# A change to a kernel

A Trainium2 kernel in raw Bass. Each change is traced through the code before it is run; then its result is given, and at the end why.

## The inputs

From the reference program:

~~~python
kernel_name = 'mk_adaln_d1_jaxref_r8_b8d599'
~~~

The reference program's inputs, by name, type and shape:

~~~text
L0_attn_x: float32 [8, 1024, 128]
L0_attn_Wr: float32 [128, 128]
L0_attn_Wk: float32 [128, 128]
L0_attn_Wv: float32 [128, 128]
L0_attn_Ww: float32 [128, 128]
L0_attn_Wo: float32 [128, 128]
L0_ffn_shared_gate: float32 [256, 128]
L0_ffn_shared_up: float32 [256, 128]
L0_ffn_shared_down: float32 [128, 256]
L0_ffn_gate_w: float32 [8, 128, 256]
L0_ffn_up_w: float32 [8, 128, 256]
L0_ffn_down_w: float32 [8, 256, 128]
L0_ffn_router_w: float32 [8, 128]
L0_ffn_routing_bias: float32 [8]
L0_c: float32 [8, 128]
L0_wmod: float32 [128, 768]
~~~

## The kernel

This version passes the check below. Parts that the changes do not touch are left out, as marked.

~~~python
from contextlib import ExitStack
import concourse.bass as bass
from concourse import mybir
ALU = mybir.AluOpType
ACT = mybir.ActivationFunctionType
F32 = mybir.dt.float32
BF16 = mybir.dt.bfloat16
I32 = mybir.dt.int32
U32 = mybir.dt.uint32
AX_X = mybir.AxisListType.X
P = 128
def need(engine, semaphore, count):
    if isinstance(count, int) and count <= 0:
        return
    engine.wait_ge(semaphore, count)
def wait_apart(engine, semaphore, count, met):
    if not isinstance(count, int):
        count = engine.to_reg(count)
    engine.wait_ge(met, 1)
    engine.wait_ge(semaphore, count)
def landed(k, slot, ring, each=16):
    return (each // ring) * k + (each - (each // ring) * slot)
def build(nc, x, Wr, Wk, Wv, Ww, Wo, shared_gate, shared_up, shared_down, gate_w, up_w, down_w,
          router_w, routing_bias, c, wmod, out):
    NB, T, D = x.shape
    NH = 16
    HD = D // NH
    E, _, I = gate_w.shape
    M = I // P
    K = 2
    NT = T // P
    CH = 512
    NC = T // CH
    TC = CH // P
    TOKENS = NB * T
    CAP = TOKENS
    BODY = 4
    TILES = -(-(TOKENS * K // P + E - 1) // BODY) * BODY
    SPARE_TILES = TILES - TOKENS * K // P
    SPARE0 = E * CAP
    TRASH0 = SPARE0 + SPARE_TILES * P
    ROWS = TRASH0 + E * P
    W = 132
    YPAD0 = TOKENS * K
    YROWS = YPAD0 + E * P + SPARE_TILES * P
    LN_EPS = 1e-5
    RMS_EPS = 1.1920928955078125e-07
    with ExitStack() as ctx:
        def sb(name, shape, dt=F32):
            return ctx.enter_context(nc.sbuf_tensor(name, shape, dt))
        def sem(name):
            return ctx.enter_context(nc.semaphore(name))
        bank = [ctx.enter_context(nc.psum_tensor(f"bank{i}", [P, 512], F32)) for i in range(8)]
        expert_rows = nc.dram_tensor("expert_rows", (ROWS, W), F32).ap()
        result_rows = nc.dram_tensor("result_rows", (YROWS, D), F32).ap()
        mod_rows = nc.dram_tensor("mod_rows", (NB, 4 * D), F32).ap()
        ident = sb("ident", [P, P])
        head_ones = sb("head_ones", [P, P])
        before = sb("before", [P, P], BF16)
# ... lines 60 to 63 left out
        iota_i = sb("iota_i", [P, 256], I32)
# ... lines 65 to 68 left out
        lane = sb("lane", [P, 1])
        pad_dest = sb("pad_dest", [P, E])
        trash_row = sb("trash_row", [P, E])
# ... lines 72 to 85 left out
        WE = 2 * I + M * D
        Wexp = sb("Wexp", [P, E * WE])
# ... lines 88 to 103 left out
        wsig = sb("wsig", [P, T])
        ksT = sb("ksT", [P, T])
        stateT = sb("stateT", [P, T])
        outT = sb("outT", [P, T])
# ... lines 108 to 139 left out
        guT = sb("guT", [P, M, T])
        counts = sb("counts", [P, E])
        tmpf = sb("tmpf", [P, E])
        tmpi = sb("tmpi", [P, E], I32)
        tilesi = sb("tilesi", [P, E], I32)
        tilesf = sb("tilesf", [P, E])
        modi = sb("modi", [P, E], I32)
        modf = sb("modf", [P, E])
        ends = sb("ends", [P, E])
        skip = sb("skip", [P, E])
        ones_e = sb("ones_e", [P, E])
        padr = sb("padr", [P, E])
        padv = sb("padv", [P, E])
        padd = sb("padd", [P, E])
        pad_slot = sb("pad_slot", [P, E], I32)
        pad_rows = sb("pad_rows", [P, E, W])
        spare_rows = sb("spare_rows", [P, SPARE_TILES, W])
        tile_iota = sb("tile_iota", [1, TILES])
# ... lines 158 to 160 left out
        tab_g = sb("tab_g", [1, 2, TILES])
        tab = sb("tab", [1, 2 * TILES], I32)
        XR = 4
        xt = [sb(f"xt{i}", [P, W]) for i in range(XR)]
        meta = [sb(f"meta{i}", [P, 2]) for i in range(XR)]
        xT = [sb(f"xT{i}", [P, P]) for i in range(2)]
        sge = [sb(f"sge{i}", [P, I]) for i in range(2)]
        pe_in = [sb(f"gu{i}", [P, I]) for i in range(2)]
        guTe = [sb(f"guTe{i}", [P, I]) for i in range(2)]
        ye = [sb(f"ye{i}", [P, D]) for i in range(XR)]
# ... lines 171 to 174 left out
        S = {}
        for name in (
# ... lines 177 to 188 left out
            "table_step", "table_ready", "spare_ready", "spare_stored", "pad_ready", "pads_scattered",
            "xtT_ready", "xT_done", "gate_up_ready", "silu_done", "meta_done", "gu_done", "guT_psum", "guT_done",
# ... lines 191 to 196 left out
        xt_loaded = [sem(f"xt_loaded{i}") for i in range(XR)]
        y_scattered = [sem(f"y_scattered{i}") for i in range(XR)]
# ... lines 199 to 204 left out
        def mod_at(b, which):
            return mod_row[:, bass.ds((b * 4 + which) * D, D)]
        def resid_tiles(b, t, n):
            return res_v[:, bass.ds((b * NT + t) * D, n * D)]
# ... lines 209 to 213 left out
        SS, LG, PO, CN = 0, 8, 8 + NT * E, 8 + 2 * NT * E
        block = ctx.enter_context(nc.Block())
        def pipeline(eng, step):
            step(-1, 1, True, False, False)
            step(0, 0, True, True, False)
            step(1, 1, True, True, True)
            with eng.Fori(2, NB - 3, 2) as b:
                step(b, 0, True, True, True)
                step(b + 1, 1, True, True, True)
            step(NB - 2, 0, True, True, True)
            step(NB - 1, 1, False, True, True)
            step(NB, 0, False, False, True)
        @block.sync
        def _(sp):
# ... lines 228 to 244 left out
            for e in range(E):
                wg = Wexp[:, e * WE:(e + 1) * WE]
                sp.dma_start(wg[:, 0:I], gate_w[e]).then_inc(S["expert_w_loaded"], 16)
                sp.dma_start(wg[:, I:2 * I], up_w[e]).then_inc(S["expert_w_loaded"], 16)
                sp.dma_start(wg[:, 2 * I:WE].rearrange("p (m h) -> p m h", m=M),
                             down_w[e].rearrange("(m p) h -> p m h", p=P)).then_inc(S["expert_w_loaded"], 16)
            sp.wait_ge(S["spare_ready"], 1)
            sp.dma_start(expert_rows[SPARE0:TRASH0, :].rearrange("(n p) w -> p n w", p=P), spare_rows[:])\
                .then_inc(S["spare_stored"], 16)
            def load_x(b, par):
                sp.wait_ge(S["x1_ready"], b - 1)
                sp.dma_start(xb[par][:], x_v[:, bass.ds(b * NT, NT), :]).then_inc(x_loaded[par], 16)
            with sp.Fori(2, NB - 1, 2) as b:
                load_x(b, 0)
                load_x(b + 1, 1)
            def load_tile(j, r):
                first = sp.value_load(tab[0:1, bass.ds(TILES + j, 1)], min_val=0, max_val=SPARE0 + (SPARE_TILES - 1) * P)
                need(sp, S["xtT_ready"], j - XR + 1)
                need(sp, S["meta_done"], j - XR + 1)
                sp.dma_start(xt[r][:], expert_rows[bass.ds(first, P), :]).then_inc(xt_loaded[r], 16)
            sp.wait_ge(S["table_ready"], 1)
            for i in range(2):
                sp.wait_ge(rows_scattered[i], 16 * NT * K * NB // 2)
            sp.wait_ge(S["pads_scattered"], 16 * E)
            sp.wait_ge(S["spare_stored"], 16)
            for j in range(XR):
                load_tile(j, j)
# ... lines 272 to 274 left out
            def load_y(n, r):
                need(sp, S["y_sum"], n - 1)
                sp.dma_start(yb[r], y_v[:, bass.ds(n * TC, TC), :, :]).then_inc(yb_loaded[r], 16)
            def store(n, r):
                sp.wait_ge(S["fin_ready"], n + 1)
                sp.dma_start(out_v[:, bass.ds(n * TC, TC), :], fin[r]).then_inc(out_stored[r], 16)
            for r in range(XR):
                sp.wait_ge(y_scattered[r], 16 * TILES // XR)
# ... lines 283 to 293 left out
        def _(pool):
            pool.memset(ident[:], 0.0).then_inc(S["pool_const"], 1)
            pool.memset(head_ones[:], 1.0).then_inc(S["pool_const"], 1)
            pool.memset(before[:], 1.0).then_inc(S["pool_const"], 1)
            pool.memset(ones_bf[:], 1.0).then_inc(S["pool_const"], 1)
            pool.memset(ones_col[:], 1.0).then_inc(S["pool_const"], 1)
            pool.memset(minus_half[:], -0.5).then_inc(S["pool_const"], 1)
            pool.memset(pad_rows[:], 0.0).then_inc(S["pool_const"], 1)
            pool.memset(spare_rows[:], 0.0).then_inc(S["pool_const"], 1)
            for i in range(2):
                pool.memset(rows[i][:, :, :, D:W], 0.0).then_inc(S["pool_const"], 1)
# ... lines 305 to 320 left out
            iotas = [
                (iota_i[:, 0:E], [[1, E]], 0, 0),
                (iota_i[:, E:2 * E], [[CAP, E]], 0, 0),
                (iota_i[:, 2 * E:2 * E + NT * K], [[K * P, NT], [1, K]], 0, K),
                (iota_i[:, 32:33], [[1, 1]], 0, 1),
                (iota_i[:, 40:40 + E], [[P, E]], YPAD0, 1),
                (iota_i[:, 48:48 + E], [[P, E]], TRASH0, 1),
                (iota_i[:, 56:56 + SPARE_TILES], [[P, SPARE_TILES]], YPAD0 + E * P, 1),
                (iota_i[0:1, 64:64 + TILES], [[1, TILES]], 0, 0),
            ]
            for o, pattern, base, cm in iotas:
                pool.iota(o, pattern=pattern, base=base, channel_multiplier=cm).then_inc(S["iota_done"], 1)
            def power(out_, in_, ready, b, done):
                pool.wait_ge(ready, b + 1)
                pool.tensor_tensor(out_[:], in_[:], minus_half[:], ALU.pow).then_inc(done, 1)
            def scatter(b, par, columns):
                for q in columns:
                    pool.indirect_dma_start(
                        expert_rows, bass.IndirectOffsetOnAxis(ap=slots[:, q:q + 1], axis=0),
                        rows[par][:, q % NT, q // NT, :], None).then_inc(rows_scattered[par], 16)
            def step(b, par, front, middle, back):
                if front:
                    power(rstd1, var1, S["var1_ready"], b + 1, S["rstd1_ready"])
                if middle:
                    power(rstd3, var3, S["var3_ready"], b, S["rstd3_ready"])
                if back:
                    wait_apart(pool, S["slots_ready"], b, S["pool_const"])
                    pool.wait_ge(S["rows2_ready"], b)
                    pool.wait_ge(S["meta_ready"], b)
                    scatter(b - 1, 1 - par, range(0, 4))
                if middle:
                    power(rstd2, var2, S["var2_ready"], b, S["rstd2_ready"])
                if back:
                    scatter(b - 1, 1 - par, range(4, NT * K))
            pipeline(pool, step)
            pool.wait_ge(S["pad_ready"], 1)
            for e in range(E):
                pool.indirect_dma_start(
                    expert_rows, bass.IndirectOffsetOnAxis(ap=pad_slot[:, e:e + 1], axis=0),
                    pad_rows[:, e, :], None).then_inc(S["pads_scattered"], 16)
            def put(j, r):
                wait_apart(pool, S["y_done"], j + 1, S["pool_const"])
                pool.indirect_dma_start(
                    result_rows, bass.IndirectOffsetOnAxis(ap=meta[r][:, 0:1].bitcast(I32), axis=0),
                    ye[r][:], None).then_inc(y_scattered[r], 16)
# ... lines 366 to 369 left out
        def _(pe):
# ... lines 371 to 379 left out
            pe.wait_ge(S["csilu_ready"], 1)
            pe.transpose(bank[2][:, 0:NB], csilu[:], ident[0:NB, 0:NB]).then_inc(S["setup_psum"], 1)
            pe.wait_ge(S["setup_copied"], 2)
            half = 3 * D
# ... lines 384 to 395 left out
            def step(b, par, front, middle, back):
# ... lines 397 to 472 left out
                if middle:
                    pe.wait_ge(S["h2_ready"], g + 1)
                    for n in range(NC):
                        if n == 0:
                            pe.wait_ge(S["h1T_ready"], NC * (g + 2) if front else NC * NB)
                        else:
                            pe.wait_ge(S["h2T_ready"], NC * g + n)
# ... lines 480 to 490 left out
            bx = [bank[0], bank[1]]
            bgu = [bank[2], bank[3]]
            bp = [bank[6], bank[7]]
            by = [bank[4], bank[5]]
            def turn(j, r):
                pe.wait_ge(xt_loaded[r], landed(j, r, XR))
                pe.transpose(bx[r % 2][:, 0:P], xt[r][:, 0:P], ident[:]).then_inc(S["xtT_ready"], 1)
            def gate_up(j, r, e):
                pe.wait_ge(S["xT_done"], j + 1)
                pe.matmul(bgu[r % 2][:], xT[r % 2][:], Wexp[:, bass.ds(e, 2 * I)], start=True, stop=True)\
                    .then_inc(S["gate_up_ready"], 1)
            def turn_gu(j, r):
                pe.wait_ge(S["gu_done"], j + 1)
                for m in range(M):
                    if m == M - 1:
                        need(pe, S["y_done"], j - 2)
                    last = pe.transpose(bp[r % 2][:, m * P:(m + 1) * P], pe_in[r % 2][:, m * P:(m + 1) * P], ident[:])
                last.then_inc(S["guT_psum"], 1)
            def down(j, r, e):
                pe.wait_ge(S["guT_done"], j + 1)
                for m in range(M):
                    last = pe.matmul(by[r % 2][:, 0:D], guTe[r % 2][:, m * P:(m + 1) * P],
                                     Wexp[:, bass.ds(e + (2 * I + m * D), D)], start=(m == 0), stop=(m == M - 1))
                last.then_inc(S["y_psum"], 1)
            def experts_of(j, n):
                return list(nc.values_load_multi_w_load_instructions(
                    tab[0:1, bass.ds(j, n)], engines=[mybir.EngineType.PE], min_val=0, max_val=(E - 1) * WE,
                    skip_runtime_bounds_check_because="the table's values are clamped")[1])
            pe.wait_ge(S["base_ready"], NB * NC)
            pe.wait_ge(S["h2T_ready"], NB * NC)
            pe.wait_ge(S["pos_done"], NB)
            pe.wait_ge(S["expert_w_loaded"], 16 * 3 * E)
            pe.wait_ge(S["table_ready"], 1)
            e = experts_of(0, BODY + 2)
            turn(0, 0)
            turn(1, 1)
            gate_up(0, 0, e[0])
            turn(2, 2)
            gate_up(1, 1, e[1])
            turn_gu(0, 0)
            def step_e(j, r, e_prev, e_next, turns=True, gates=True):
                if turns:
                    turn(j + 2, (r + 2) % BODY)
                if gates:
                    gate_up(j + 1, (r + 1) % BODY, e_next)
                turn_gu(j, r)
                down(j - 1, (r - 1) % BODY, e_prev)
            for j in range(1, BODY + 1):
                step_e(j, j % BODY, e[j - 1], e[j + 1])
            with pe.Fori(BODY + 1, TILES - 2 - BODY, BODY) as j:
                e = experts_of(j - 1, BODY)
                ahead = experts_of(j + (BODY - 1), 2)
                e = e + ahead
                for q in range(BODY):
                    step_e(j + q, (1 + q) % BODY, e[q], e[q + 2])
            e = experts_of(TILES - BODY, BODY)
            for j in range(TILES - 3, TILES):
                q = j - (TILES - BODY)
                step_e(j, j % BODY, e[q - 1], e[q + 1] if j + 1 < TILES else None,
                       turns=j + 2 < TILES, gates=j + 1 < TILES)
            down(TILES - 1, (TILES - 1) % BODY, e[BODY - 1])
        @block.scalar
        def _(act):
            act.wait_ge(S["mod_w_loaded"], 32)
            act.activation(csilu[:], craw[:], ACT.Silu).then_inc(S["csilu_ready"], 1)
            def step(b, par, front, middle, back):
                f, g, h = b + 1, b, b - 1
                if back:
                    for q in range(NC * M):
                        act.wait_ge(S["gate_ready"], 4 * h + q + 1)
                        need(act, S["gu_ready"], 4 * h)
                        act.activation(sg[:, q, :], b_gate[q % 2][:], ACT.Silu).then_inc(S["silu_ready"], 1)
                if front:
                    act.wait_ge(S["col_ready"], f + 1)
                    for n in range(NC):
                        act.wait_ge(S["xT_ready"], NC * f + n + 1)
                        need(act, S["v_ready"], NC * f)
                        act.activation(h1T[:, n * CH:(n + 1) * CH], b_T[:], ACT.Identity, bias=cur_col[:, 0:1],
                                       scale=cur_col[:, 1:2]).then_inc(S["h1T_ready"], 1)
                    need(act, S["out_ready"], NC * f)
                    for n in range(NC):
                        at = slice(n * CH, (n + 1) * CH)
                        act.wait_ge(S["r_ready"], NC * f + n + 1)
                        act.activation(rT[:, at], b_proj[0][:], ACT.Sigmoid).then_inc(S["r_done"], 1)
                        act.wait_ge(S["w_ready"], NC * f + n + 1)
                        act.activation(wsig[:, at], b_proj[1][:], ACT.Sigmoid).then_inc(S["w_done"], 1)
                        act.wait_ge(S["ks_ready"], NC * f + n + 1)
                        act.activation(ksT[:, at], b_proj[0][:], ACT.Copy).then_inc(S["ks_done"], 1)
                    for n in range(NC):
                        at = slice(n * CH, (n + 1) * CH)
                        act.wait_ge(S["out_ready"], NC * f + n + 1)
                        need(act, S["ss_ready"], f)
                        act.activation(sqT[:, at], outT[:, at], ACT.Square).then_inc(S["sq_ready"], 1)
                if middle:
                    act.wait_ge(S["h2_ready"], g + 1)
                    act.activation(rows[par][:, :, 1, 0:D], rows[par][:, :, 0, 0:D], ACT.Copy).then_inc(S["rows2_ready"], 1)
                    need(act, S["up_ready"], 4 * (g - 1) if isinstance(g, int) else 4 * g - 4)
                    for n in range(NC):
                        act.wait_ge(S["h2xT_ready"], NC * g + n + 1)
                        act.activation(h2T[par][:, n * CH:(n + 1) * CH], b_T[:], ACT.Copy).then_inc(S["h2T_ready"], 1)
                    act.wait_ge(S["logits_ready"], g + 1)
                    act.activation(probs[:], logits[:], ACT.Sigmoid).then_inc(S["probs_ready"], 1)
            pipeline(act, step)
            def copy_x(j, r):
                act.wait_ge(S["xtT_ready"], j + 1)
                act.activation(xT[r % 2][:], bank[r % 2][:, 0:P], ACT.Copy).then_inc(S["xT_done"], 1)
            def silu(j, r):
                act.wait_ge(S["gate_up_ready"], j + 1)
                act.activation(sge[r % 2][:], bank[2 + r % 2][:, 0:I], ACT.Silu).then_inc(S["silu_done"], 1)
            copy_x(0, 0)
            copy_x(1, 1)
            silu(0, 0)
            copy_x(2, 2)
            silu(1, 1)
            for j in range(1, BODY + 1):
                copy_x(j + 2, (j + 2) % BODY)
                silu(j + 1, (j + 1) % BODY)
            with act.Fori(BODY + 1, TILES - 2 - BODY, BODY) as j:
                for q in range(BODY):
                    copy_x(j + (q + 2), (1 + q + 2) % BODY)
                    silu(j + (q + 1), (1 + q + 1) % BODY)
            copy_x(TILES - 1, (TILES - 1) % BODY)
            silu(TILES - 2, (TILES - 2) % BODY)
            silu(TILES - 1, (TILES - 1) % BODY)
        @block.vector
        def _(dve):
            dve.wait_ge(S["iota_done"], 8)
# ... lines 618 to 621 left out
            dve.tensor_copy(lane[:], iota_i[:, 32:33])
            dve.tensor_copy(pad_dest[:], iota_i[:, 40:40 + E])
            dve.tensor_copy(trash_row[:], iota_i[:, 48:48 + E])
            dve.wait_ge(S["pool_const"], 12)
            dve.tensor_copy(spare_rows[:, :, D:D + 1].bitcast(I32).rearrange("p t o -> p (t o)"),
                            iota_i[:, 56:56 + SPARE_TILES]).then_inc(S["spare_ready"], 1)
            dve.tensor_copy(pad_rows[:, :, D:D + 1].bitcast(I32).rearrange("p t o -> p (t o)"), iota_i[:, 40:40 + E])
            dve.tensor_copy(tile_iota[:], iota_i[0:1, 64:64 + TILES]).then_inc(S["dve_const"], 1)
            dve.wait_ge(S["dve_const"], 1)
            dve.wait_ge(S["setup_psum"], 1)
            for i, w in enumerate((WrT, WvT, WwT, WoT)):
# ... lines 633 to 659 left out
            def scattered(b, par):
                batch = 16 * K * NT
                return (batch // 2) * b - (batch // 2) * par
            def norm_stats(src, stats, mv, var, count, s_stats, s_mv, s_var):
                for t in range(NT):
                    last = dve.bn_stats(stats[:, t, :], src(t))
                last.then_inc(s_stats, 1)
                wait_apart(dve, s_stats, count, S["dve_const"])
                for t in range(NT):
                    last = dve.bn_aggr(mv[:, t, :], stats[:, t, :])
                last.then_inc(s_mv, 1)
                dve.wait_ge(s_mv, count)
                dve.tensor_scalar(var[:], mv[:, :, 1], LN_EPS, None, ALU.add).then_inc(s_var, 1)
            def step(b, par, front, middle, back):
                f, g, h = b + 1, b, b - 1
                def mult(q):
                    n, m = q // M, q % M
                    dve.wait_ge(S["up_ready"], 4 * h + q + 1)
                    dve.wait_ge(S["silu_ready"], 4 * h + q + 1)
                    if q == 0:
                        need(dve, S["down_ready"], NC * h)
                    dve.tensor_tensor(guT[:, m, n * CH:(n + 1) * CH], sg[:, q, :], b_up[q % 2][:], ALU.mult)\
                        .then_inc(S["gu_ready"], 1)
# ... lines 683 to 781 left out
                if middle:
# ... lines 783 to 805 left out
                    dve.tensor_tensor(rows[par][:, :, :, D + 1], top[:, :, 0:K],
                                      rden[:].unsqueeze(2).to_broadcast([P, NT, K]), ALU.mult)
                    dve.tensor_copy(rows[par][:, :, :, D].bitcast(I32), dest_next[:]).then_inc(S["meta_ready"], 1)
                    dve.wait_ge(S["onehot_done"], g + 1)
                    need(dve, S["pos_ready"], g)
# ... lines 811 to 815 left out
                    dve.wait_ge(S["picks_sum_done"], g + 1)
                    dve.tensor_tensor(picks_before[:], picks_sum[:], picks[:], ALU.subtract).then_inc(S["picks_ready"], 1)
                    dve.wait_ge(S["meta_ready"], g + 1)
                    dve.tensor_scalar(dest_next[:], dest_next[:], float(K * T), None, ALU.add)
            pipeline(dve, step)
            count = [0]
            def then(instruction):
                count[0] += 1
                instruction.then_inc(S["table_step"], 1)
                dve.wait_ge(S["table_step"], count[0])
            then(dve.tensor_tensor(counts[:], tmpf[:], region_rows[:], ALU.subtract))
            then(dve.tensor_scalar(tmpi[:], counts[:], float(P - 1), None, ALU.add))
            then(dve.tensor_scalar(tilesi[:], tmpi[:], 7, None, ALU.arith_shift_right))
            then(dve.tensor_copy(tilesf[:], tilesi[:]))
            then(dve.tensor_tensor_scan(ends[:], ones_e[:], tilesf[:], 0.0, ALU.mult, ALU.add))
            then(dve.tensor_scalar(skip[:], tilesf[:], -1.0, float(CAP // P), ALU.mult, ALU.add))
# ... lines 832 to 838 left out
            dve.tensor_scalar(tab[:, TILES:2 * TILES], tab_g[:, 1, :], float(P), None, ALU.mult)
            dve.tensor_scalar(tab[:, 0:TILES], tab_f[:, 0, :], float(E - 1), float(WE), ALU.min, ALU.mult).then_inc(S["table_ready"], 1)
            then(dve.tensor_copy(tmpi[:], counts[:]))
            then(dve.tensor_scalar(modi[:], tmpi[:], P - 1, None, ALU.bitwise_and))
            then(dve.tensor_copy(modf[:], modi[:]))
            then(dve.tensor_scalar(padv[:], modf[:], lane[:, 0:1], float(P), ALU.add, ALU.is_lt))
            then(dve.scalar_tensor_tensor(out=padd[:], in0=modf[:], scalar=0.0, in1=padv[:], op0=ALU.is_gt, op1=ALU.mult))
            then(dve.tensor_scalar(padr[:], tmpf[:], lane[:, 0:1], None, ALU.add))
            then(dve.tensor_tensor(padr[:], padr[:], trash_row[:], ALU.subtract))
            then(dve.tensor_tensor(padr[:], padr[:], padd[:], ALU.mult))
            dve.tensor_tensor(pad_slot[:], padr[:], trash_row[:], ALU.add).then_inc(S["pad_ready"], 1)
            def mult_e(j, r):
                dve.wait_ge(S["silu_done"], j + 1)
                dve.tensor_tensor(pe_in[r % 2][:], sge[r % 2][:], bank[2 + r % 2][:, I:2 * I], ALU.mult)\
                    .then_inc(S["gu_done"], 1)
            def copy_gu(j, r):
                dve.wait_ge(S["guT_psum"], j + 1)
                dve.tensor_copy(guTe[r % 2][:], bank[6 + r % 2][:, 0:I]).then_inc(S["guT_done"], 1)
            def copy_meta(j, r):
                dve.wait_ge(xt_loaded[r], landed(j, r, XR))
                need(dve, y_scattered[r], (16 // XR) * j - (16 // XR) * r)
                dve.tensor_copy(meta[r][:], xt[r][:, D:D + 2]).then_inc(S["meta_done"], 1)
            def scale_y(j, r):
                dve.wait_ge(S["y_psum"], j + 1)
                dve.wait_ge(S["meta_done"], j + 1)
                dve.tensor_scalar(ye[r][:], bank[4 + r % 2][:, 0:D], meta[r][:, 1:2], None, ALU.mult)\
                    .then_inc(S["y_done"], 1)
            copy_meta(0, 0)
            mult_e(0, 0)
            copy_meta(1, 1)
            mult_e(1, 1)
            copy_gu(0, 0)
            def step_e(j, r, gates=True):
                if gates:
                    copy_meta(j + 1, (r + 1) % BODY)
                    mult_e(j + 1, (r + 1) % BODY)
                copy_gu(j, r)
                scale_y(j - 1, (r - 1) % BODY)
            for j in range(1, BODY + 1):
                step_e(j, j % BODY)
            with dve.Fori(BODY + 1, TILES - 2 - BODY, BODY) as j:
                for q in range(BODY):
                    step_e(j + q, (1 + q) % BODY)
            for j in range(TILES - 3, TILES):
                step_e(j, j % BODY, gates=j + 1 < TILES)
            scale_y(TILES - 1, (TILES - 1) % BODY)
            def combine(b, n, r, i):
                dve.wait_ge(yb_loaded[r], 16 * (b + 1))
                dve.tensor_tensor(acc[r], yb[r][:, :, 0, :], yb[r][:, :, 1, :], ALU.add).then_inc(S["y_sum"], 1)
                dve.wait_ge(S["y_sum"], i + 1)
                dve.tensor_tensor(acc[r], acc[r], mod_at(b, 3).unsqueeze(1).to_broadcast([P, TC, D]), ALU.mult)\
                    .then_inc(S["y_gated"], 1)
                dve.wait_ge(S["y_gated"], i + 1)
                need(dve, out_stored[r], 16 * b)
                dve.tensor_tensor(fin[r].rearrange("p t d -> p (t d)"), acc[r].rearrange("p t d -> p (t d)"),
                                  resid_tiles(b, n * TC, TC), ALU.add).then_inc(S["fin_ready"], 1)
            for n in range(NC):
                combine(0, n, n, n)
# ... lines 897 to 899 left out
_INS = ["L0_attn_x", "L0_attn_Wr", "L0_attn_Wk", "L0_attn_Wv", "L0_attn_Ww", "L0_attn_Wo", "L0_ffn_shared_gate",
        "L0_ffn_shared_up", "L0_ffn_shared_down", "L0_ffn_gate_w", "L0_ffn_up_w", "L0_ffn_down_w",
        "L0_ffn_router_w", "L0_ffn_routing_bias", "L0_c", "L0_wmod"]
def kernel(**inputs):
# ... lines 904 to 908 left out
    for name in _INS:
        a = np.ascontiguousarray(inputs[name])
        arrays[f"in_{name}"] = a
        args.append(nc.dram_tensor(f"in_{name}", a.shape, mybir.dt.from_np(a.dtype), kind="ExternalInput").ap())
    out = nc.dram_tensor("out_0", inputs["L0_attn_x"].shape, F32, kind="ExternalOutput").ap()
# ... lines 914 to 917 left out
~~~

## The check

Each version is built for the chip and then run in the instruction-level simulator with its race detector on. The run must end, and the outputs must be finite and agree with the reference within bounds. A version can fail by a data race, a semaphore race, a deadlock, NaN or inf, wrong values, a read of memory that it has not written, or a refusal by the build. The simulator fills memory that was never written with NaN and refuses most reads of bytes that still belong to an earlier tile.

## Change 1, to the kernel above

~~~diff
--- before.py
+++ after.py
@@ -33,16 +33,17 @@
     NC = T // CH
     TC = CH // P
     TOKENS = NB * T
-    CAP = TOKENS
+    TR = 2 * P
+    HB = TR // P
+    REGION = TOKENS + TR
     BODY = 4
-    TILES = -(-(TOKENS * K // P + E - 1) // BODY) * BODY
-    SPARE_TILES = TILES - TOKENS * K // P
-    SPARE0 = E * CAP
-    TRASH0 = SPARE0 + SPARE_TILES * P
-    ROWS = TRASH0 + E * P
+    TILES = -(-(TOKENS * K // TR + E - 1) // BODY) * BODY
+    SPARE_TILES = TILES - TOKENS * K // TR
+    SPARE0 = E * REGION
+    ROWS = SPARE0 + SPARE_TILES * TR
     W = 132
     YPAD0 = TOKENS * K
-    YROWS = YPAD0 + E * P + SPARE_TILES * P
+    YROWS = YPAD0 + (E + SPARE_TILES) * TR
     LN_EPS = 1e-5
     RMS_EPS = 1.1920928955078125e-07
     with ExitStack() as ctx:
@@ -66,9 +67,6 @@
         region_rows = sb("region_rows", [P, E])
         running = sb("running", [P, E])
         dest_next = sb("dest_next", [P, NT, K])
-        lane = sb("lane", [P, 1])
-        pad_dest = sb("pad_dest", [P, E])
-        trash_row = sb("trash_row", [P, E])
         rraw = sb("rraw", [E, P])
         craw = sb("craw", [NB, D])
         bias_row = sb("bias_row", [P, E])
@@ -143,31 +141,26 @@
         tmpi = sb("tmpi", [P, E], I32)
         tilesi = sb("tilesi", [P, E], I32)
         tilesf = sb("tilesf", [P, E])
-        modi = sb("modi", [P, E], I32)
-        modf = sb("modf", [P, E])
         ends = sb("ends", [P, E])
         skip = sb("skip", [P, E])
         ones_e = sb("ones_e", [P, E])
-        padr = sb("padr", [P, E])
-        padv = sb("padv", [P, E])
-        padd = sb("padd", [P, E])
-        pad_slot = sb("pad_slot", [P, E], I32)
-        pad_rows = sb("pad_rows", [P, E, W])
-        spare_rows = sb("spare_rows", [P, SPARE_TILES, W])
+        pad_rows = sb("pad_rows", [P, E, HB, W])
+        spare_rows = sb("spare_rows", [P, SPARE_TILES * HB, W])
         tile_iota = sb("tile_iota", [1, TILES])
         passed = guT[0:1].rearrange("a m n -> a (m n)")[:, 0:TILES * E].rearrange("a (j e) -> a j e", e=E)
         passed_skip = sg[0:1].rearrange("a m n -> a (m n)")[:, 0:TILES * E].rearrange("a (j e) -> a j e", e=E)
         tab_f = sb("tab_f", [1, 2, TILES])
         tab_g = sb("tab_g", [1, 2, TILES])
-        tab = sb("tab", [1, 2 * TILES], I32)
+        tab = sb("tab", [1, 2 * TILES + E], I32)
         XR = 4
-        xt = [sb(f"xt{i}", [P, W]) for i in range(XR)]
-        meta = [sb(f"meta{i}", [P, 2]) for i in range(XR)]
-        xT = [sb(f"xT{i}", [P, P]) for i in range(2)]
-        sge = [sb(f"sge{i}", [P, I]) for i in range(2)]
-        pe_in = [sb(f"gu{i}", [P, I]) for i in range(2)]
-        guTe = [sb(f"guTe{i}", [P, I]) for i in range(2)]
-        ye = [sb(f"ye{i}", [P, D]) for i in range(XR)]
+        xt = [sb(f"xt{i}", [P, HB, W]) for i in range(XR)]
+        meta = [sb(f"meta{i}", [P, HB, 2]) for i in range(XR)]
+        halves = lambda a: [a[:, 0:CH], a[:, CH:2 * CH]]
+        xT = [ksT[:, i * TR:(i + 1) * TR] for i in range(2)]
+        wc = halves(wsig)
+        sge = halves(outT)
+        guTe = [guT[:, 0, i * M * TR:(i + 1) * M * TR].rearrange("p (m t) -> p m t", m=M) for i in range(2)]
+        ye = [stateT[:, i * TR:(i + 1) * TR].rearrange("p (n d) -> p n d", n=HB) for i in range(XR)]
         yb = [rows[i][:].rearrange("p t k w -> p (t k w)")[:, 0:CH * K].rearrange("p (t k d) -> p t k d", k=K, d=D)
               for i in range(2)]
         acc = [h1T[:, i * CH:(i + 1) * CH].rearrange("p (t d) -> p t d", d=D) for i in range(2)]
@@ -186,8 +179,8 @@
             "picks_done", "picks_sum_done", "picks_ready", "den_done", "rden_done", "meta_ready",
             "pos_ready", "pos_done", "prod_done", "slotf_done", "slots_ready",
             "gate_ready", "up_ready", "silu_ready", "gu_ready", "sd_scaled", "down_ready", "base_ready",
-            "table_step", "table_ready", "spare_ready", "spare_stored", "pad_ready", "pads_scattered",
-            "xtT_ready", "xT_done", "gate_up_ready", "silu_done", "meta_done", "gu_done", "guT_psum", "guT_done",
+            "table_step", "ends_ready", "table_ready", "spare_ready", "spare_stored", "pads_stored",
+            "xtT_ready", "xT_done", "wc_done", "e_gate_ready", "e_up_ready", "silu_done", "meta_done", "gu_done",
             "y_psum", "y_done",
             "y_sum", "y_gated", "fin_ready",
         ):
@@ -212,6 +205,13 @@
         b_gate = [bank[6], bank[2]]
         b_up = [bank[7], bank[3]]
         SS, LG, PO, CN = 0, 8, 8 + NT * E, 8 + 2 * NT * E
+        e_x = [bank[0], bank[1]]
+        e_gate, e_up = [bank[2], bank[3]], [bank[4], bank[5]]
+        e_y = [bank[6], bank[7]]
+        def weights_of(j, engine):
+            return nc.values_load_multi_w_load_instructions(
+                tab[0:1, bass.ds(j, 1)], engines=[engine], min_val=0, max_val=(E - 1) * WE,
+                skip_runtime_bounds_check_because="the table's values are clamped")[1][0]
         block = ctx.enter_context(nc.Block())
         def pipeline(eng, step):
             step(-1, 1, True, False, False)
@@ -249,7 +249,7 @@
                 sp.dma_start(wg[:, 2 * I:WE].rearrange("p (m h) -> p m h", m=M),
                              down_w[e].rearrange("(m p) h -> p m h", p=P)).then_inc(S["expert_w_loaded"], 16)
             sp.wait_ge(S["spare_ready"], 1)
-            sp.dma_start(expert_rows[SPARE0:TRASH0, :].rearrange("(n p) w -> p n w", p=P), spare_rows[:])\
+            sp.dma_start(expert_rows[SPARE0:ROWS, :].rearrange("(n p) w -> p n w", p=P), spare_rows[:])\
                 .then_inc(S["spare_stored"], 16)
             def load_x(b, par):
                 sp.wait_ge(S["x1_ready"], b - 1)
@@ -258,14 +258,20 @@
                 load_x(b, 0)
                 load_x(b + 1, 1)
             def load_tile(j, r):
-                first = sp.value_load(tab[0:1, bass.ds(TILES + j, 1)], min_val=0, max_val=SPARE0 + (SPARE_TILES - 1) * P)
+                first = sp.value_load(tab[0:1, bass.ds(TILES + j, 1)], min_val=0, max_val=SPARE0 + (SPARE_TILES - 1) * TR)
                 need(sp, S["xtT_ready"], j - XR + 1)
                 need(sp, S["meta_done"], j - XR + 1)
-                sp.dma_start(xt[r][:], expert_rows[bass.ds(first, P), :]).then_inc(xt_loaded[r], 16)
+                sp.dma_start(xt[r][:], expert_rows[bass.ds(first, TR), :].rearrange("(p n) w -> p n w", n=HB)).then_inc(xt_loaded[r], 16)
+            sp.wait_ge(S["ends_ready"], 1)
+            for e in range(E):
+                end = sp.value_load(tab[0:1, 2 * TILES + e:2 * TILES + e + 1], min_val=e * REGION,
+                                    max_val=e * REGION + TOKENS)
+                sp.dma_start(expert_rows[bass.ds(end, TR), :].rearrange("(p n) w -> p n w", n=HB), pad_rows[:, e])\
+                    .then_inc(S["pads_stored"], 16)
             sp.wait_ge(S["table_ready"], 1)
             for i in range(2):
                 sp.wait_ge(rows_scattered[i], 16 * NT * K * NB // 2)
-            sp.wait_ge(S["pads_scattered"], 16 * E)
+            sp.wait_ge(S["pads_stored"], 16 * E)
             sp.wait_ge(S["spare_stored"], 16)
             for j in range(XR):
                 load_tile(j, j)
@@ -279,7 +285,7 @@
                 sp.wait_ge(S["fin_ready"], n + 1)
                 sp.dma_start(out_v[:, bass.ds(n * TC, TC), :], fin[r]).then_inc(out_stored[r], 16)
             for r in range(XR):
-                sp.wait_ge(y_scattered[r], 16 * TILES // XR)
+                sp.wait_ge(y_scattered[r], 16 * HB * TILES // XR)
             load_y(0, 0)
             load_y(1, 1)
             with sp.Fori(0, NB * NC - 3, 2) as n:
@@ -320,13 +326,11 @@
                                pattern=[[HD, NH], [0, HD]], channel_multiplier=-1).then_inc(S["ident_ready"], 1)
             iotas = [
                 (iota_i[:, 0:E], [[1, E]], 0, 0),
-                (iota_i[:, E:2 * E], [[CAP, E]], 0, 0),
+                (iota_i[:, E:2 * E], [[REGION, E]], 0, 0),
                 (iota_i[:, 2 * E:2 * E + NT * K], [[K * P, NT], [1, K]], 0, K),
-                (iota_i[:, 32:33], [[1, 1]], 0, 1),
-                (iota_i[:, 40:40 + E], [[P, E]], YPAD0, 1),
-                (iota_i[:, 48:48 + E], [[P, E]], TRASH0, 1),
-                (iota_i[:, 56:56 + SPARE_TILES], [[P, SPARE_TILES]], YPAD0 + E * P, 1),
-                (iota_i[0:1, 64:64 + TILES], [[1, TILES]], 0, 0),
+                (iota_i[:, 32:32 + E * HB], [[P, E * HB]], YPAD0, 1),
+                (iota_i[:, 64:64 + SPARE_TILES * HB], [[P, SPARE_TILES * HB]], YPAD0 + E * TR, 1),
+                (iota_i[0:1, 96:96 + TILES], [[1, TILES]], 0, 0),
             ]
             for o, pattern, base, cm in iotas:
                 pool.iota(o, pattern=pattern, base=base, channel_multiplier=cm).then_inc(S["iota_done"], 1)
@@ -353,16 +357,12 @@
                 if back:
                     scatter(b - 1, 1 - par, range(4, NT * K))
             pipeline(pool, step)
-            pool.wait_ge(S["pad_ready"], 1)
-            for e in range(E):
-                pool.indirect_dma_start(
-                    expert_rows, bass.IndirectOffsetOnAxis(ap=pad_slot[:, e:e + 1], axis=0),
-                    pad_rows[:, e, :], None).then_inc(S["pads_scattered"], 16)
             def put(j, r):
                 wait_apart(pool, S["y_done"], j + 1, S["pool_const"])
-                pool.indirect_dma_start(
-                    result_rows, bass.IndirectOffsetOnAxis(ap=meta[r][:, 0:1].bitcast(I32), axis=0),
-                    ye[r][:], None).then_inc(y_scattered[r], 16)
+                for i in range(HB):
+                    pool.indirect_dma_start(
+                        result_rows, bass.IndirectOffsetOnAxis(ap=meta[r][:, i, 0:1].bitcast(I32), axis=0),
+                        ye[r][:, i, :], None).then_inc(y_scattered[r], 16)
             with pool.Fori(0, TILES - BODY + 1, BODY) as j:
                 for r in range(BODY):
                     put(j + r, r)
@@ -488,67 +488,51 @@
                                          RwT[:], start=True, stop=True)
                     last.then_inc(S["logits_psum"], 1)
             pipeline(pe, step)
-            bx = [bank[0], bank[1]]
-            bgu = [bank[2], bank[3]]
-            bp = [bank[6], bank[7]]
-            by = [bank[4], bank[5]]
             def turn(j, r):
                 pe.wait_ge(xt_loaded[r], landed(j, r, XR))
-                pe.transpose(bx[r % 2][:, 0:P], xt[r][:, 0:P], ident[:]).then_inc(S["xtT_ready"], 1)
-            def gate_up(j, r, e):
+                for i in range(HB):
+                    if i == HB - 1:
+                        need(pe, S["wc_done"], j)
+                    last = pe.transpose(e_x[r % 2][:, i * P:(i + 1) * P], xt[r][:, i, 0:D], ident[:])
+                last.then_inc(S["xtT_ready"], 1)
+            def gate_up(j, r):
                 pe.wait_ge(S["xT_done"], j + 1)
-                pe.matmul(bgu[r % 2][:], xT[r % 2][:], Wexp[:, bass.ds(e, 2 * I)], start=True, stop=True)\
-                    .then_inc(S["gate_up_ready"], 1)
-            def turn_gu(j, r):
+                for banks, at, done in ((e_gate, 0, "e_gate_ready"), (e_up, I, "e_up_ready")):
+                    for m in range(M):
+                        if at and m == M - 1:
+                            need(pe, S["y_done"], j - 2)
+                        last = pe.matmul(banks[r % 2][:, m * TR:(m + 1) * TR],
+                                         wc[r % 2][:, at + m * P:at + (m + 1) * P], xT[r % 2], start=True, stop=True)
+                    last.then_inc(S[done], 1)
+            def down(j, r, e):
                 pe.wait_ge(S["gu_done"], j + 1)
-                for m in range(M):
-                    if m == M - 1:
-                        need(pe, S["y_done"], j - 2)
-                    last = pe.transpose(bp[r % 2][:, m * P:(m + 1) * P], pe_in[r % 2][:, m * P:(m + 1) * P], ident[:])
-                last.then_inc(S["guT_psum"], 1)
-            def down(j, r, e):
-                pe.wait_ge(S["guT_done"], j + 1)
-                for m in range(M):
-                    last = pe.matmul(by[r % 2][:, 0:D], guTe[r % 2][:, m * P:(m + 1) * P],
-                                     Wexp[:, bass.ds(e + (2 * I + m * D), D)], start=(m == 0), stop=(m == M - 1))
+                for i in range(HB):
+                    for m in range(M):
+                        last = pe.matmul(e_y[r % 2][:, i * D:(i + 1) * D], guTe[r % 2][:, m, i * P:(i + 1) * P],
+                                         Wexp[:, bass.ds(e + (2 * I + m * D), D)], start=(m == 0), stop=(m == M - 1))
                 last.then_inc(S["y_psum"], 1)
-            def experts_of(j, n):
-                return list(nc.values_load_multi_w_load_instructions(
-                    tab[0:1, bass.ds(j, n)], engines=[mybir.EngineType.PE], min_val=0, max_val=(E - 1) * WE,
-                    skip_runtime_bounds_check_because="the table's values are clamped")[1])
+            def step_e(j, r, turns=True, gates=True):
+                e = weights_of(j, mybir.EngineType.PE)
+                if turns:
+                    turn(j + 2, (r + 2) % BODY)
+                if gates:
+                    gate_up(j + 1, (r + 1) % BODY)
+                down(j, r, e)
             pe.wait_ge(S["base_ready"], NB * NC)
             pe.wait_ge(S["h2T_ready"], NB * NC)
             pe.wait_ge(S["pos_done"], NB)
             pe.wait_ge(S["expert_w_loaded"], 16 * 3 * E)
             pe.wait_ge(S["table_ready"], 1)
-            e = experts_of(0, BODY + 2)
             turn(0, 0)
             turn(1, 1)
-            gate_up(0, 0, e[0])
-            turn(2, 2)
-            gate_up(1, 1, e[1])
-            turn_gu(0, 0)
-            def step_e(j, r, e_prev, e_next, turns=True, gates=True):
-                if turns:
-                    turn(j + 2, (r + 2) % BODY)
-                if gates:
-                    gate_up(j + 1, (r + 1) % BODY, e_next)
-                turn_gu(j, r)
-                down(j - 1, (r - 1) % BODY, e_prev)
-            for j in range(1, BODY + 1):
-                step_e(j, j % BODY, e[j - 1], e[j + 1])
-            with pe.Fori(BODY + 1, TILES - 2 - BODY, BODY) as j:
-                e = experts_of(j - 1, BODY)
-                ahead = experts_of(j + (BODY - 1), 2)
-                e = e + ahead
+            gate_up(0, 0)
+            for j in range(BODY):
+                step_e(j, j)
+            with pe.Fori(BODY, TILES - BODY, BODY) as j:
                 for q in range(BODY):
-                    step_e(j + q, (1 + q) % BODY, e[q], e[q + 2])
-            e = experts_of(TILES - BODY, BODY)
-            for j in range(TILES - 3, TILES):
-                q = j - (TILES - BODY)
-                step_e(j, j % BODY, e[q - 1], e[q + 1] if j + 1 < TILES else None,
-                       turns=j + 2 < TILES, gates=j + 1 < TILES)
-            down(TILES - 1, (TILES - 1) % BODY, e[BODY - 1])
+                    step_e(j + q, q)
+            for j in range(TILES - BODY, TILES):
+                step_e(j, j % BODY, turns=j + 2 < TILES, gates=j + 1 < TILES)
         @block.scalar
         def _(act):
             act.wait_ge(S["mod_w_loaded"], 32)
@@ -593,40 +577,34 @@
             pipeline(act, step)
             def copy_x(j, r):
                 act.wait_ge(S["xtT_ready"], j + 1)
-                act.activation(xT[r % 2][:], bank[r % 2][:, 0:P], ACT.Copy).then_inc(S["xT_done"], 1)
+                act.activation(xT[r % 2], e_x[r % 2][:, 0:TR], ACT.Copy).then_inc(S["xT_done"], 1)
             def silu(j, r):
-                act.wait_ge(S["gate_up_ready"], j + 1)
-                act.activation(sge[r % 2][:], bank[2 + r % 2][:, 0:I], ACT.Silu).then_inc(S["silu_done"], 1)
+                act.wait_ge(S["e_gate_ready"], j + 1)
+                act.activation(sge[r % 2], e_gate[r % 2][:], ACT.Silu).then_inc(S["silu_done"], 1)
+            def step_e(j, r, turns=True):
+                silu(j, r)
+                if turns:
+                    copy_x(j + 2, (r + 2) % BODY)
             copy_x(0, 0)
             copy_x(1, 1)
-            silu(0, 0)
-            copy_x(2, 2)
-            silu(1, 1)
-            for j in range(1, BODY + 1):
-                copy_x(j + 2, (j + 2) % BODY)
-                silu(j + 1, (j + 1) % BODY)
-            with act.Fori(BODY + 1, TILES - 2 - BODY, BODY) as j:
+            with act.Fori(0, TILES - BODY, BODY) as j:
                 for q in range(BODY):
-                    copy_x(j + (q + 2), (1 + q + 2) % BODY)
-                    silu(j + (q + 1), (1 + q + 1) % BODY)
-            copy_x(TILES - 1, (TILES - 1) % BODY)
-            silu(TILES - 2, (TILES - 2) % BODY)
-            silu(TILES - 1, (TILES - 1) % BODY)
+                    step_e(j + q, q)
+            for j in range(TILES - BODY, TILES):
+                step_e(j, j % BODY, turns=j + 2 < TILES)
         @block.vector
         def _(dve):
-            dve.wait_ge(S["iota_done"], 8)
+            dve.wait_ge(S["iota_done"], 6)
             dve.tensor_copy(expert_iota[:], iota_i[:, 0:E])
             dve.tensor_copy(region_rows[:], iota_i[:, E:2 * E])
             dve.tensor_copy(running[:], iota_i[:, E:2 * E])
             dve.tensor_copy(dest_next[:], iota_i[:, 2 * E:2 * E + NT * K].rearrange("p (t k) -> p t k", k=K))
-            dve.tensor_copy(lane[:], iota_i[:, 32:33])
-            dve.tensor_copy(pad_dest[:], iota_i[:, 40:40 + E])
-            dve.tensor_copy(trash_row[:], iota_i[:, 48:48 + E])
             dve.wait_ge(S["pool_const"], 12)
             dve.tensor_copy(spare_rows[:, :, D:D + 1].bitcast(I32).rearrange("p t o -> p (t o)"),
-                            iota_i[:, 56:56 + SPARE_TILES]).then_inc(S["spare_ready"], 1)
-            dve.tensor_copy(pad_rows[:, :, D:D + 1].bitcast(I32).rearrange("p t o -> p (t o)"), iota_i[:, 40:40 + E])
-            dve.tensor_copy(tile_iota[:], iota_i[0:1, 64:64 + TILES]).then_inc(S["dve_const"], 1)
+                            iota_i[:, 64:64 + SPARE_TILES * HB]).then_inc(S["spare_ready"], 1)
+            dve.tensor_copy(pad_rows[:].rearrange("p e n w -> p (e n) w")[:, :, D:D + 1].bitcast(I32).rearrange("p t o -> p (t o)"),
+                            iota_i[:, 32:32 + E * HB])
+            dve.tensor_copy(tile_iota[:], iota_i[0:1, 96:96 + TILES]).then_inc(S["dve_const"], 1)
             dve.wait_ge(S["dve_const"], 1)
             dve.wait_ge(S["setup_psum"], 1)
             for i, w in enumerate((WrT, WvT, WwT, WoT)):
@@ -823,12 +801,13 @@
                 count[0] += 1
                 instruction.then_inc(S["table_step"], 1)
                 dve.wait_ge(S["table_step"], count[0])
+            dve.tensor_copy(tab[:, 2 * TILES:2 * TILES + E], tmpf[0:1, :]).then_inc(S["ends_ready"], 1)
             then(dve.tensor_tensor(counts[:], tmpf[:], region_rows[:], ALU.subtract))
-            then(dve.tensor_scalar(tmpi[:], counts[:], float(P - 1), None, ALU.add))
-            then(dve.tensor_scalar(tilesi[:], tmpi[:], 7, None, ALU.arith_shift_right))
+            then(dve.tensor_scalar(tmpi[:], counts[:], float(TR - 1), None, ALU.add))
+            then(dve.tensor_scalar(tilesi[:], tmpi[:], TR.bit_length() - 1, None, ALU.arith_shift_right))
             then(dve.tensor_copy(tilesf[:], tilesi[:]))
             then(dve.tensor_tensor_scan(ends[:], ones_e[:], tilesf[:], 0.0, ALU.mult, ALU.add))
-            then(dve.tensor_scalar(skip[:], tilesf[:], -1.0, float(CAP // P), ALU.mult, ALU.add))
+            then(dve.tensor_scalar(skip[:], tilesf[:], -1.0, float(REGION // TR), ALU.mult, ALU.add))
             over_e = lambda a: a.unsqueeze(1).to_broadcast([1, TILES, E])
             then(dve.tensor_tensor(passed[:], tile_iota[:].unsqueeze(2).to_broadcast([1, TILES, E]),
                                    over_e(ends[0:1, :]), ALU.is_ge))
@@ -836,51 +815,46 @@
             dve.tensor_reduce(tab_f[:, 0, :], passed[:], AX_X, ALU.add)
             then(dve.tensor_reduce(tab_f[:, 1, :], passed_skip[:], AX_X, ALU.add))
             then(dve.tensor_tensor(tab_g[:, 1, :], tab_f[:, 1, :], tile_iota[:], ALU.add))
-            dve.tensor_scalar(tab[:, TILES:2 * TILES], tab_g[:, 1, :], float(P), None, ALU.mult)
+            dve.tensor_scalar(tab[:, TILES:2 * TILES], tab_g[:, 1, :], float(TR), None, ALU.mult)
             dve.tensor_scalar(tab[:, 0:TILES], tab_f[:, 0, :], float(E - 1), float(WE), ALU.min, ALU.mult).then_inc(S["table_ready"], 1)
-            then(dve.tensor_copy(tmpi[:], counts[:]))
-            then(dve.tensor_scalar(modi[:], tmpi[:], P - 1, None, ALU.bitwise_and))
-            then(dve.tensor_copy(modf[:], modi[:]))
-            then(dve.tensor_scalar(padv[:], modf[:], lane[:, 0:1], float(P), ALU.add, ALU.is_lt))
-            then(dve.scalar_tensor_tensor(out=padd[:], in0=modf[:], scalar=0.0, in1=padv[:], op0=ALU.is_gt, op1=ALU.mult))
-            then(dve.tensor_scalar(padr[:], tmpf[:], lane[:, 0:1], None, ALU.add))
-            then(dve.tensor_tensor(padr[:], padr[:], trash_row[:], ALU.subtract))
-            then(dve.tensor_tensor(padr[:], padr[:], padd[:], ALU.mult))
-            dve.tensor_tensor(pad_slot[:], padr[:], trash_row[:], ALU.add).then_inc(S["pad_ready"], 1)
             def mult_e(j, r):
+                dve.wait_ge(S["e_up_ready"], j + 1)
                 dve.wait_ge(S["silu_done"], j + 1)
-                dve.tensor_tensor(pe_in[r % 2][:], sge[r % 2][:], bank[2 + r % 2][:, I:2 * I], ALU.mult)\
+                dve.tensor_tensor(guTe[r % 2].rearrange("p m t -> p (m t)"), sge[r % 2], e_up[r % 2][:], ALU.mult)\
                     .then_inc(S["gu_done"], 1)
-            def copy_gu(j, r):
-                dve.wait_ge(S["guT_psum"], j + 1)
-                dve.tensor_copy(guTe[r % 2][:], bank[6 + r % 2][:, 0:I]).then_inc(S["guT_done"], 1)
+            def copy_w(j, r, e):
+                dve.tensor_copy(wc[r % 2], Wexp[:, bass.ds(e, 2 * I)]).then_inc(S["wc_done"], 1)
             def copy_meta(j, r):
                 dve.wait_ge(xt_loaded[r], landed(j, r, XR))
-                need(dve, y_scattered[r], (16 // XR) * j - (16 // XR) * r)
-                dve.tensor_copy(meta[r][:], xt[r][:, D:D + 2]).then_inc(S["meta_done"], 1)
+                need(dve, y_scattered[r], (16 * HB // XR) * j - (16 * HB // XR) * r)
+                dve.tensor_copy(meta[r][:], xt[r][:, :, D:D + 2]).then_inc(S["meta_done"], 1)
             def scale_y(j, r):
+                dve.wait_ge(S["meta_done"], j + 1)
                 dve.wait_ge(S["y_psum"], j + 1)
-                dve.wait_ge(S["meta_done"], j + 1)
-                dve.tensor_scalar(ye[r][:], bank[4 + r % 2][:, 0:D], meta[r][:, 1:2], None, ALU.mult)\
-                    .then_inc(S["y_done"], 1)
-            copy_meta(0, 0)
-            mult_e(0, 0)
-            copy_meta(1, 1)
-            mult_e(1, 1)
-            copy_gu(0, 0)
-            def step_e(j, r, gates=True):
-                if gates:
-                    copy_meta(j + 1, (r + 1) % BODY)
-                    mult_e(j + 1, (r + 1) % BODY)
-                copy_gu(j, r)
-                scale_y(j - 1, (r - 1) % BODY)
-            for j in range(1, BODY + 1):
-                step_e(j, j % BODY)
-            with dve.Fori(BODY + 1, TILES - 2 - BODY, BODY) as j:
+                for i in range(HB):
+                    last = dve.tensor_scalar(ye[r][:, i, :], e_y[r % 2][:, i * D:(i + 1) * D], meta[r][:, i, 1:2], None,
+                                             ALU.mult)
+                last.then_inc(S["y_done"], 1)
+            def step_e(j, r, copies=True, scales=True):
+                if copies:
+                    e = weights_of(j + 2, mybir.EngineType.DVE)
+                mult_e(j, r)
+                if copies:
+                    copy_w(j + 2, (r + 2) % BODY, e)
+                copy_meta(j, r)
+                if scales:
+                    scale_y(j - 1, (r - 1) % BODY)
+            dve.wait_ge(S["expert_w_loaded"], 16 * 3 * E)
+            dve.wait_ge(S["table_ready"], 1)
+            for j in range(2):
+                copy_w(j, j, weights_of(j, mybir.EngineType.DVE))
+            for j in range(BODY):
+                step_e(j, j, scales=j > 0)
+            with dve.Fori(BODY, TILES - BODY, BODY) as j:
                 for q in range(BODY):
-                    step_e(j + q, (1 + q) % BODY)
-            for j in range(TILES - 3, TILES):
-                step_e(j, j % BODY, gates=j + 1 < TILES)
+                    step_e(j + q, q)
+            for j in range(TILES - BODY, TILES):
+                step_e(j, j % BODY, copies=j + 2 < TILES)
             scale_y(TILES - 1, (TILES - 1) % BODY)
             def combine(b, n, r, i):
                 dve.wait_ge(yb_loaded[r], 16 * (b + 1))
~~~

### Trace

1. The diff, in order.
- Constants: TR = 256, HB = 2, REGION = TOKENS + 256; TILES, SPARE_TILES, ROWS and YROWS recomputed; trash rows gone.
- Buffers: pad scratch removed; `pad_rows`, `xt`, `meta` gain a half axis, and the middle axis of `spare_rows` grows HB times; `tab` gains E columns; `xT`, `wc`, `sge`, `guTe`, `ye` become views of `ksT`, `wsig`, `outT`, `guT`, `stateT`.
- Semaphores: `ends_ready`, `pads_stored`, `wc_done`, `e_gate_ready`, `e_up_ready` added; pad and transpose ones removed.
- Banks: `e_x` 0/1, `e_gate` 2/3, `e_up` 4/5, `e_y` 6/7; helper `weights_of`.
- SP: pad stores at runtime offsets, 256-row loads, final `y_scattered` count times HB.
- Pool: six iotas, no pad scatter, two scatters per `put`.
- PE, ACT, DVE: expert loop rewritten; DVE copies gate/up weights into `wc`; the GU transpose is gone.

2. Shapes. The views imply T = 1024, D = 128, I = 256, M = 2. `xT` is two slices of 256 columns; `ye` is four of 256, exactly T; `guTe` is two of 512 inside `guT[:, 0]`. A gate bank takes m = 0 in columns 0:256 and m = 1 in 256:512, 2 KiB in all. `e_y` uses 256 columns. Each lhsT is [128,128] and each rhs has 256 columns. All shapes are legal. The removed `xT`, `sge`, `gu`, `guTe`, `ye` offset the larger pads, so no space sum is needed.

3. Do pads cover what a tile load reads? Expert e's data ends at `end`; the store writes [end, end+256). A partial last tile reaches at most 255 rows past `end`. The maximum, e*REGION + TOKENS + 256, is the next region's start. The pads are disjoint from scattered rows. SP waits `pads_stored` at 16*E before `load_tile`. The pad data is an early DVE write, with `ends_ready` much later on the same queue. `tmpf`'s writer is in lines left out, but the old first `then(...)` read it at the same point. Closed.

4. Tables. `skip` uses REGION // TR and starts scale by TR, so a tile past all experts lands at SPARE0 + (j - used)*256, as intended. `iota_done` is 6 for six entries. Row indices `YPAD0 + ...` are distinct for pads and spares and fit YROWS. Closed.

5. Loop trips. PE, DVE: 0..3 unrolled, Fori from 4 to TILES - BODY exclusive, then the last four; ACT starts its Fori at 0. Every j is run once on each engine. `copy_w` runs for 0, 1, then j+2 up to TILES-1: TILES increments in all.

6. Reuse in the steady state.
- `e_x[j%2]` is overwritten by turn(j+2); gate_up(j), earlier on PE, waited `xT_done` j+1. Closed.
- `xT` is overwritten by copy_x(j+2), which waits `xtT_ready` j+3; turn(j+2) follows gate_up(j) on PE, and the Trainium skill's tensor-engine page says matmuls complete in program order. Closed.
- `e_gate`, `e_up`, `sge`: gate_up(j+2) follows down(j), which waits `gu_done` j+1, so silu(j) and mult_e(j) are over. Closed.
- `guTe`: mult_e(j+2) waits `e_up_ready` j+3, and gate_up(j+2) follows down(j). Closed.
- `e_y`: down(j) follows gate_up(j+1), which needs `y_done` j-1, so scale_y(j-2) is over. In the last step there is no gate_up, but `gu_done` TILES comes from mult_e(TILES-1), which follows scale_y(TILES-3) on DVE. Closed.
- `meta` and `ye`: at j = 4, r = 0 copy_meta waits 8*4 - 0 = 32, both scatters of the slot. Closed.

7. `wc` write after read: copy_w(j+2) follows mult_e(j), which waited `e_up_ready` j+1, so all of gate_up(j)'s reads are over. Closed.

8. `wc` read after write: which wait gives gate_up its weights? gate_up itself waits only `xT_done` j+1. The wait on `wc_done` sits in turn: `need(pe, S["wc_done"], j)`. turn(1) waits 1, so gate_up(0) has copy 0. In step j, turn(j+2) waits `wc_done` j+2, hence copies 0..j+1, and gate_up(j+1) follows. For j = 0: turn(2) waits 2, and gate_up(1) reads copy 1. For a middle step, j = 20: turn(22) waits 22, and gate_up(21) reads copy 21. These are covered.

9. The last trips. Step TILES-3: turn(TILES-1) waits `wc_done` TILES-1, so copies 0..TILES-2; gate_up(TILES-2) is covered. Step TILES-2: `turns=j + 2 < TILES` is false, so there is no turn and no wait; `gates` is true, so gate_up(TILES-1) runs. It needs copy TILES-1, which is `wc_done` TILES, and no PE instruction ever waits for that.

10. Does another wait cover it? On DVE, step TILES-3 is mult_e(TILES-3), copy_w(TILES-1), copy_meta(TILES-3), scale_y(TILES-4).
- PE's preceding down(TILES-3) waits `gu_done` TILES-2, which is mult_e(TILES-3), the instruction just before the copy.
- `xT_done` TILES comes from ACT's copy_x(TILES-1), after silu(TILES-3); ACT's expert loop waits only on PE semaphores. turn(TILES-1) saw `wc_done` TILES-1 only.
- `xt_loaded` for tile TILES-1 goes back to `meta_done` TILES-4, set by copy_meta(TILES-5).
- Inside gate_up(TILES-1), `need(pe, S["y_done"], j - 2)` asks for TILES-3, which is scale_y(TILES-4), after the copy on DVE. This does order the copy, but it stands only before the last up matmul, at `at and m == M - 1`. Both gate matmuls and the first up matmul are issued before it.
So three matmuls read `wc[1]` while copy_w(TILES-1) may still be writing it, with nothing between the two. A late copy would also leave tile TILES-3's weights there.

11. Remaining places. DVE waits `expert_w_loaded` and `table_ready` before `weights_of`. For a deadlock: turn(j+2) needs copy_w(j+1), which needs mult_e(j-1), which needs gate_up(j-1), already issued; gate_up(j+1)'s `y_done` j-1 needs down(j-2), already issued. There is no cycle. The aliased buffers' earlier readers lie partly in left-out step lines; PE's opening waits precede the expert use of the banks.

12. Weighing. Build, tables and steady-state ring reuse hold. The one fault is the tail: skipping the last turn drops the only `wc_done` wait for the last gate_up, leaving DVE's write and PE's reads of `wc[1]` unordered on every schedule. Wrong values are possible only if the copy loses, whereas the race detector needs only the missing order. The forecast is a data race on `wsig`'s second half.

Verdict before the run: it fails with a data race (chance of passing: 8 in 100).

### Result

The version failed with a data race.

~~~text
RaceCondition: Single-core race (core 0)
READ(wsig) without proper synchronization with prior op WRITE(wsig) which is DVE instruction #1299, but this READ is only synchronized with DVE instructions through #1298.
Prior Instruction I-4066 : DVE TensorCopy out=[dt.float32@wsig_set+512:[[1024, 128], [1, 512]]] in=[dt.float32@Wexp_set:R[DVE_tmp_4069][[6144, 128], [1, 512]]]  update:S[wc_done]++1
Current Instruction I-1979 :  PE Matmult wait:S[xT_done]>=72 out=[dt.float32@bank3_set:[[512, 128], [1, 256]]] in=[dt.float32@ksT_set+256:[[1024, 128], [1, 256]], dt.float32@wsig_set+512:[[1024, 128], [1, 128]]] start_tensor_calc=True stop_tensor_calc=True tile_size=(128, 128) tile_position=(0, 0) 
~~~

## Trying a fix

Steps 9 and 10 found it. The reader, waiting `xT_done` >= 72, is the first matmul of gate_up(71), reading `wc[1]` at `wsig` +512; DVE #1299 is copy_w(71), synchronized only through #1298, mult_e(69). PE must await `wc_done` 72 where the turn is skipped.

~~~diff
--- before.py
+++ after.py
@@ -517,4 +517,6 @@
                     turn(j + 2, (r + 2) % BODY)
                 if gates:
+                    if not turns:
+                        pe.wait_ge(S["wc_done"], j + 2)
                     gate_up(j + 1, (r + 1) % BODY)
                 down(j, r, e)
~~~

With `turns` false and `gates` true only at j = 70, the new wait asks for 72, all the copies DVE makes. copy_w(71) follows mult_e(69), whose gate_up(69) is already issued on PE, so no cycle appears. Every earlier step is unchanged. The remaining risk is a fault the stop hid: the last down, the final scatters or the combine, whose buffers are partly in left-out lines. The printed counts there agree, 16 * 2 * 72 / 4 = 576 per slot. Chance of passing: 86 in 100.

The patched version passed the check.

The pass confirms that the missing order lay at `gate_up(71)` and that nothing behind it fails this check; the patched version was not run on a chip. The patch cures the fault: the three unguarded matmuls now follow the copy they read. It gives up no part of the change and no overlap that a correct program could keep. The same wait inside `gate_up`, asking for its own j + 1, would serve as well.

## Why change 1 failed

The rule comes from the message and the Trainium skill's overview page: engines run independently, and unsynchronised access to the same memory is a real hazard. A later wait on PE cannot protect a matmul issued before it. A chip could multiply tile 71 by tile 69's weights (not run). The passing kernel before the change read `Wexp` directly, which is never rewritten in the expert loop.

The trace in hindsight. Steps 9 and 10 decided it. Recounted with TILES = 72, their figures hold: `wc_done` 71, `gu_done` 70, `meta_done` 68, `y_done` 69.

Step 8 is false in "gate_up itself waits only `xT_done` j+1": it also has `need(pe, S["y_done"], j - 2)` before the last up matmul, as step 10 states. Step 2 is false in "each rhs has 256 columns": that holds for the gate and up matmuls, while `down` takes `D` = 128 columns of `Wexp` as its rhs; the shapes are legal all the same.

The result confirms the forecast of a race on the second half of `wsig`. The pass of the patched version settles, for the simulator, the deadlock question of step 11 and the early readers of the aliased buffers, which rested on left-out lines.

To carry over. When a wait that guards one buffer is placed inside another helper that runs a step ahead, check the peeled last trips where that helper is switched off while the guarded reader still runs.
